# A change to a kernel

A Trainium2 kernel in Tile. Each change is traced through the code before it is run; then its result is given, and at the end why.

## The inputs

From the reference program:

~~~python
kernel_name = 'mk_sandwich_d2_jaxref_r8_917bb6'
~~~

The reference program's inputs, by name, type and shape:

~~~text
L0_attn_x: float32 [2, 1024, 256]
L0_attn_wq_codes: float32 [256, 2048]
L0_attn_wq_scales: float32 [8, 2048]
L0_attn_bq: float32 [2048]
L0_attn_wk_codes: float32 [256, 2048]
L0_attn_wk_scales: float32 [8, 2048]
L0_attn_bk: float32 [2048]
L0_attn_wv_codes: float32 [256, 2048]
L0_attn_wv_scales: float32 [8, 2048]
L0_attn_bv: float32 [2048]
L0_attn_wo_codes: float32 [2048, 256]
L0_attn_wo_scales: float32 [64, 256]
L0_attn_bo: float32 [256]
L0_ffn_gate_w: float32 [704, 256]
L0_ffn_up_w: float32 [704, 256]
L0_ffn_down_w: float32 [256, 704]
L0_ffn_gate_s: float32 [704]
L0_ffn_up_s: float32 [704]
L0_ffn_down_s: float32 [256]
L1_attn_w_attn: float32 [256, 768]
L1_attn_b_attn: float32 [768]
L1_attn_w_proj: float32 [256, 256]
L1_attn_b_proj: float32 [256]
L1_ffn_gate_w: float32 [16, 256]
L1_ffn_Wg: float32 [16, 256, 128]
L1_ffn_Wu: float32 [16, 256, 128]
L1_ffn_Wd: float32 [16, 128, 256]
L1_ffn_sWg: float32 [256, 256]
L1_ffn_sWu: float32 [256, 256]
L1_ffn_sWd: float32 [256, 256]
~~~

## The kernel

This version passes the check below. Parts that the changes do not touch are left out, as marked.

~~~python
import math
from contextlib import ExitStack
import concourse.bass as bass
import concourse.tile as tile
from concourse import mybir
from concourse.masks import make_identity
F32 = mybir.dt.float32
F16 = mybir.dt.float16
BF16 = mybir.dt.bfloat16
I32 = mybir.dt.int32
AF = mybir.ActivationFunctionType
ALU = mybir.AluOpType
AX = mybir.AxisListType
PSUM = bass.MemoryType.PSUM
DRAM = bass.MemoryType.DRAM
P = 128
B, T, D = 2, 1024, 256
NT = T // P
H0, HD0 = 16, 128
INTER = 704
NI = 6
H1, HD1 = 16, 16
E, IM, TOPK = 16, 128, 8
# ... lines 24 to 29 left out
class Net:
# ... lines 31 to 34 left out
    def rstd(self, var, eps, w):
        nc, sp = self.nc, self.small
# ... lines 37 to 43 left out
        t = sp.tile([P, NT], F32, name="rs_t")[:, :n]
        for _ in range(3):
            nc.vector.scalar_tensor_tensor(t, y, -0.5, y, op0=ALU.mult, op1=ALU.mult)
            nc.vector.tensor_mul(t, t, v)
            nc.vector.scalar_tensor_tensor(y, t, 1.5, y, op0=ALU.add, op1=ALU.mult)
        return y
    def stats(self, src, n):
        nc, sp = self.nc, self.small
        mv = sp.tile([P, NT, 2], F32, name="ln_mv")
        for i in range(n):
            st = sp.tile([P, 6], F32, name="ln_st")
            nc.vector.bn_stats(st, src(i))
            nc.vector.bn_aggr(mv[:, i, :], st)
        r = self.rstd(mv[:, :n, 1], EPS, n)
# ... lines 58 to 96 stand in the diff
            nc.vector.tensor_scalar(
# ... lines 98 to 109 stand in the diff
        nc.vector.scalar_tensor_tensor(dst_lo, src, scale, dst_hi, op0=ALU.mult, op1=ALU.subtract)
    def setup(self, ctx):
        nc, tc = self.nc, self.tc
        self.const = ctx.enter_context(tc.tile_pool(name="const", bufs=1))
        self.small = ctx.enter_context(tc.tile_pool(name="small", bufs=4))
        self.work = ctx.enter_context(tc.tile_pool(name="work", bufs=1))
        self.dram = ctx.enter_context(tc.tile_pool(name="dram", bufs=2, space=DRAM))
        self.pss = ctx.enter_context(tc.tile_pool(name="pss", bufs=2, space=PSUM))
        self.psa = ctx.enter_context(tc.tile_pool(name="psa", bufs=2, space=PSUM))
        self.psp = ctx.enter_context(tc.tile_pool(name="psp", bufs=2, space=PSUM))
        c = self.const
        self.ident_f = c.tile([P, P], F32, name="ident32")
# ... lines 122 to 127 stand in the diff
        self.pre = {}
        todo = []
        for name, src, scale in (("wa", self.wa_in, WS1), ("wp", self.wp_in, WS1), ("eg", self.eg_in, WSM),
                                 ("eu", self.eu_in, WSM), ("ed", self.ed_in, WSM)):
            n = src.shape[1]
            d = self.dram.tile([P, 2, n], F16, name="pre_" + name, bufs=1)
# ... lines 134 to 141 stand in the diff
                todo.append(f)
        return todo
    def l0_setup(self):
# ... lines 145 to 147 left out
        self.bv16 = c.tile([P, 2, H0], F16, name="bv16")
# ... lines 149 to 151 left out
        s = self.work.tile([8, 256], F32, name="sel_f", tag="w_s")
# ... lines 153 to 158 left out
        self.wg = {}
    def l0_dequant(self, dst, codes, sc):
        nc = self.nc
        ps = self.psp.tile([P, 512], F32, name="psp")
        for k in range(2):
            nc.tensor.matmul(ps[:, 256 * k : 256 * k + 256], self.sel[:, k * P : (k + 1) * P],
                             sc, start=True, stop=True)
        nc.vector.tensor_mul(dst, codes, ps.rearrange("p (k f) -> p k f", k=2))
# ... lines 167 to 175 stand in the diff
        cs = w.tile([P, 2, 3, 256], F32, name="w_c")
        ss = w.tile([8, 3, 256], F32, name="w_s")
        sb = w.tile([8, 3, 256], BF16, name="w_b")
        nc.sync.dma_start(cs, self.wqkv_c[pair].rearrange("k p n f -> p k n f"))
        nc.sync.dma_start(ss, self.wqkv_s[pair])
        nc.vector.tensor_copy(sb, ss)
        for n, dst in enumerate((g["k"], g["q"], g["v"])):
            self.l0_dequant(dst[:, :, sl], cs[:, :, n, :], sb[:, n, :])
    def l0_wo(self, pair):
        nc, w = self.nc, self.work
# ... lines 186 to 188 left out
        nc.sync.dma_start(cs, self.wo_c[pair * 256 : pair * 256 + 256, :].rearrange("(k p) f -> p k f", p=P))
        nc.sync.dma_start(ss, self.wo_s[pair * 8 : pair * 8 + 8, :])
        nc.vector.tensor_copy(sb, ss)
        n = 2 * (pair % 2)
        self.l0_dequant(self.wg[pair // 2]["o"][:, n : n + 2, :], cs, sb)
    def l0_bias(self):
        nc = self.nc
        ps = self.psp.tile([P, 512], F32, name="psp")
        for h in range(H0):
# ... lines 198 to 205 stand in the diff
        nc.sync.dma_start(d, row)
        nc.sync.dma_start(self.bo_bc, d.to_broadcast([P, D]))
    def l0_qk(self, st, which, c):
        nc = self.nc
        h = st["h"]
        g, hs = self.wg[h // 4], slice((h % 4) * P, (h % 4) * P + P)
        w, bias, dst = ((g["q"], self.bqkv[:, 0, h : h + 1], st["q"]), (g["k"], self.bqkv[:, 1, h : h + 1], st["k"]))[which]
        ps = self.psp.tile([P, 512], F32, name="psp")
# ... lines 214 to 220 stand in the diff
                                       op0=ALU.add, op1=ALU.subtract)
    def l0_v(self, st, t4):
        nc = self.nc
        h = st["h"]
# ... lines 225 to 235 stand in the diff
        sl = slice(4 * t4, 4 * t4 + 4)
        nc.scalar.copy(v[:, 0, sl, :], pv)
        nc.vector.tensor_sub(v[:, 1, sl, :], pv, v[:, 0, sl, :])
    def l0_soft(self, st, qt):
        nc = self.nc
        q, k = st["q"], st["k"]
        ps = self.pss.tile([P, T], F32, name="pss")
        qs = slice(qt * P, (qt + 1) * P)
        order = [(0, 0, 0), (0, 1, 0), (0, 0, 1), (0, 1, 1), (1, 0, 0), (1, 0, 1)]
        for a, bb, c in order:
            sl = slice(c * 512, c * 512 + 512)
            nc.tensor.matmul(ps[:, sl], q[:, a, qs], k[:, bb, sl],
# ... lines 248 to 250 left out
        nc.vector.reduce_max(nm, ps, axis=AX.X)
        nb = self.small.tile([P, 1], F32, name="nb")
        nc.vector.tensor_scalar(nb, nm, -sc, LN64, op0=ALU.mult, op1=ALU.add)
        e = self.new_e()
        ch = st["ch"][qt // 4]
        nc.scalar.activation(e, ps, AF.Exp, bias=nb, scale=sc, accum_out=ch["sum"][:, qt % 4 : qt % 4 + 1])
        hl = self.new_hl().rearrange("p (a k) -> p a k", a=2)
        nc.scalar.copy(hl[:, 0, :], e)
        if qt % 8 in (1, 4, 7):
            nc.vector.tensor_sub(hl[:, 1, :], e, hl[:, 0, :])
        else:
            nc.gpsimd.tensor_sub(hl[:, 1, :], e, hl[:, 0, :])
# ... lines 263 to 269 stand in the diff
            nc.vector.reciprocal(s, s)
            rd = self.dram.tile([4, P], F32, name="rd", bufs=4)
            nc.sync.dma_start(rd.rearrange("t p -> p t"), s)
            nc.sync.dma_start(ch["r"], rd.rearrange("t p -> (t p)").unsqueeze(0).to_broadcast([P, 512]))
    def l0_av(self, st, c, part):
        nc = self.nc
        ch = st["ch"][c // 2]
        if c % 2 == 0 and part == 0:
            ch["ps"] = self.psa.tile([P, 512], F32, name="psa")
        o = (c % 2) * 256
        ps, PT, v = ch["ps"][:, o : o + 256], st["PT"][c], st["v"]
        for kt in range(4 * part, 4 * part + 4):
            for n, (a, bb) in enumerate(((0, 0), (0, 1), (1, 0))):
                nc.tensor.matmul(ps, v[:, a, kt, :], PT[:, 8 * bb + kt, :],
                                 start=(kt == 0 and n == 0), stop=(kt == 7 and n == 2))
        if part == 1 and c % 2 == 1:
            t = self.work.tile([P, 512], F32, name="ot", bufs=1)
            nc.vector.tensor_mul(t, ch["ps"], ch["r"])
            OT = st["OT"]
            h4 = st["h"] % 4
            sl = slice(c // 2 * 512, c // 2 * 512 + 512)
            nc.scalar.copy(OT[:, h4, 0, sl], t)
            nc.gpsimd.tensor_sub(OT[:, h4, 1, sl], t, OT[:, h4, 0, sl])
    def l0_out(self, st, g, t2):
        nc = self.nc
        OT, y = st["OT"], self.l0_y
        ps = self.psp.tile([P, 512], F32, name="psp")
        for i in range(2):
            t = 2 * t2 + i
            for h4 in range(4):
                for j in range(2):
                    nc.tensor.matmul(ps[:, 256 * i : 256 * i + 256], OT[:, h4, j, t * P : (t + 1) * P],
                                     self.wg[g]["o"][:, h4, :],
                                     start=(h4 == 0 and j == 0), stop=(h4 == 3 and j == 1))
        pv = ps.rearrange("p (t f) -> p t f", t=2)
        y = y[t2 // 2]
        t2 = (t2, t2 % 2)
        ys = y[:, 2 * t2[1] : 2 * t2[1] + 2, :]
        if g == 0:
            nc.vector.tensor_scalar(ys, pv, 1.0 / 64, None, op0=ALU.mult)
        else:
            nc.vector.scalar_tensor_tensor(ys, pv, 1.0 / 64, ys, op0=ALU.mult, op1=ALU.add)
# ... lines 312 to 331 stand in the diff
            if h % 4 == 0:
                st["OT"] = self.l0p.tile([P, 4, 2, T], F16, name="OT", bufs=1)
            else:
                st["OT"] = heads[-1]["OT"]
            heads.append(st)
# ... lines 337 to 355 left out
        todo, out_todo = [], []
        for s in range(n + 12):
            if s < n:
                b, h, qt = steps[s]
# ... lines 360 to 367 left out
            if 0 <= a < n:
                b, h, qt = steps[a]
                self.l0_av(heads[a // 8], qt // 2, qt % 2)
                if h % 4 == 3 and qt == 7:
# ... lines 372 to 375 left out
                    out_todo = [lambda g=h // 4, t2=t2, st=heads[a // 8]: self.l0_out(st, g, t2) for t2 in range(4)]
            if s < n:
                if qt_of(s) == 1 and s // 8 + 1 < n // 8:
                    todo = proj_pieces(s // 8 + 1)
                if todo:
                    todo.pop(0)()
            if out_todo and not (h == H0 - 1 and s % 2 and s < n):
                out_todo.pop(0)()
            filler(s)
    def ffn_weights(self):
        nc, c = self.nc, self.ffp
        self.fg = c.tile([P, 2, INTER], BF16, name="fg")
        self.fu = c.tile([P, 2, INTER], BF16, name="fu")
# ... lines 389 to 399 stand in the diff
                nc.sync.dma_start(t[:r, sl], self.fdT[(3 * k + i) * P : (3 * k + i) * P + r, :])
                nc.gpsimd.tensor_copy(self.fd[:r, 3 * k + i, :], t[:r, sl])
        gs = c.tile([P, NI], F32, name="gs")
        us = c.tile([P, NI], F32, name="us")
        for src, dst in ((self.gate_s, gs), (self.up_s, us)):
            nc.sync.dma_start(dst[:, 0:5], src[0 : 5 * P].rearrange("(k p) -> p k", p=P))
            nc.sync.dma_start(dst[0:64, 5:6], src[5 * P : INTER].unsqueeze(1))
        self.gh = c.tile([P, NI], F32, name="gh")
        self.gu = c.tile([P, NI], F32, name="gu")
        for rows, cols in ((P, slice(0, 5)), (64, slice(5, 6))):
            nc.vector.tensor_scalar(self.gh[:rows, cols], gs[:rows, cols], 0.5, None, op0=ALU.mult)
            nc.vector.scalar_tensor_tensor(self.gu[:rows, cols], gs[:rows, cols], 8.0, us[:rows, cols],
                                           op0=ALU.mult, op1=ALU.mult)
        self.ds_bc = c.tile([P, D], F32, name="ds_bc")
        nc.sync.dma_start(self.ds_bc, self.down_s.unsqueeze(0).to_broadcast([P, D]))
        nc.vector.tensor_scalar(self.ds_bc, self.ds_bc, 1.0 / 16, None, op0=ALU.mult)
# ... lines 416 to 437 stand in the diff
            nc.scalar.activation(th, pg, AF.Tanh, scale=self.gh[:rows, i : i + 1])
            nc.vector.scalar_tensor_tensor(th, th, 1.0, pg, op0=ALU.add, op1=ALU.mult)
            nc.vector.scalar_tensor_tensor(th, pu, self.gu[:rows, i : i + 1], th, op0=ALU.mult, op1=ALU.mult)
            h = st["h"]
            nc.scalar.copy(h[:rows, i, 0, :], th)
            nc.gpsimd.tensor_sub(h[:rows, i, 1, :], th, h[:rows, i, 0, :])
        def down(c):
            if c % 2 == 0:
                st["y"] = self.new_y()
            ps = self.psp.tile([P, 512], F32, name="psp")
            for t in range(2):
                for i in range(NI):
                    rows = P if i < 5 else 64
                    for j in range(2):
                        nc.tensor.matmul(ps[:, 256 * t : 256 * t + 256],
                                         st["h"][:rows, i, j, t * P : (t + 1) * P], self.fd[:rows, i, :],
                                         start=(i == 0 and j == 0), stop=(i == NI - 1 and j == 1))
            pv = ps.rearrange("p (t f) -> p t f", t=2)
            t2 = c % 2
# ... lines 457 to 464 stand in the diff
        return todo
    def l1_weights(self):
        nc, p, c = self.nc, self.work, self.const
        self.wa16 = p.tile([P, 2, 2, 3 * D], F16, name="wa16", tag="w_c")
        self.wp16 = p.tile([P, 2, 2, D], F16, name="wp16", tag="w_s")
        for src, dst in ((self.pre["wa"], self.wa16), (self.pre["wp"], self.wp16)):
            nc.sync.dma_start(dst.rearrange("p a k f -> p a (k f)"), src)
        bqk = c.tile([P, 4], F32, name="bqk")
        nc.sync.dma_start(bqk, self.ba[0 : 2 * D].rearrange("(m p) -> p m", p=P))
        nc.vector.tensor_scalar(bqk, bqk, WS1, None, op0=ALU.mult)
        self.bqk = bqk
        bv = c.tile([P, 2], F32, name="l1_bv")
        nc.sync.dma_start(bv, self.ba[2 * D : 3 * D].rearrange("(m p) -> p m", p=P))
        bv16 = c.tile([P, 2, 2], F16, name="l1_bv16")
        self.split_w(bv16[:, 0, :], bv16[:, 1, :], bv, WS1)
        ps = self.psp.tile([P, 512], F32, name="psp")
        n = 0
        for k in range(2):
            for a, w in ((0, 0), (0, 1), (1, 0)):
# ... lines 484 to 497 stand in the diff
        self.mask = c.tile([P, P], BF16, name="mask")
# ... lines 499 to 550 stand in the diff
            pv = ps.rearrange("p (t h d) -> p t h d", t=4, h=8)
# ... lines 552 to 559 stand in the diff
        units = []
        for i in range(NT):
            if i < 4:
# ... lines 563 to 566 left out
        sums, ys, live = {}, {}, {}
        def soft(u):
            i, hs = units[u]
            if hs[0] == 0:
                sums[i] = self.small.tile([P, 8], F32, name="l1_sum", bufs=3)
            nh, w = len(hs), (i + 1) * P
            ps = self.pss.tile([P, T], F32, name="pss")
            pv = ps.rearrange("p (n k) -> p n k", n=nh)[:, :, :w]
            for n, h in enumerate(hs):
# ... lines 576 to 583 stand in the diff
            nm = self.small.tile([P, 2], F32, name="l1_nm")
            nc.vector.reduce_max(nm[:, :nh], pv, axis=AX.X)
            nb = self.small.tile([P, 2], F32, name="l1_nb")
            nc.vector.tensor_scalar(nb[:, :nh], nm[:, :nh], -sc, LN64, op0=ALU.mult, op1=ALU.add)
            e = self.new_e()
            ev = e[:, : nh * w].rearrange("p (n k) -> p n k", n=nh)
            for n, h in enumerate(hs):
                nc.scalar.activation(ev[:, n, :], pv[:, n, :], AF.Exp, bias=nb[:, n : n + 1], scale=sc,
                                     accum_out=sums[i][:, h : h + 1])
            hl = self.new_hl()
            hv = hl[:, : 2 * nh * w].rearrange("p (a x) -> p a x", a=2)
# ... lines 595 to 605 left out
            PT = live["PT"][:, 16 * (u % 2) : 16 * (u % 2) + 16, :]
            nc.sync.dma_start_transpose(out=PT[:, : 2 * nh * (i + 1), :], in_=hl[:, : 2 * nh * w])
            live[u] = PT
        def av(u):
            i, hs = units[u]
            PT = live.pop(u)
# ... lines 612 to 616 left out
            for n, h in enumerate(hs):
                for kt in range(n1):
                    last = h == 7 and kt == i
# ... lines 620 to 625 left out
        def fin(i):
# ... lines 627 to 633 left out
            hl = self.small.tile([P, 2, P], F16, name="l1_yhl", bufs=2)
            nc.scalar.copy(hl[:, 0, :], yf)
            nc.gpsimd.tensor_sub(hl[:, 1, :], yf, hl[:, 0, :])
            if m == 0:
                dst = yT[:, :, i * P : (i + 1) * P]
            else:
                dst = self.small.tile([P, 2, P], F16, name="l1_yT1", bufs=2)
# ... lines 641 to 644 left out
        todo = []
        for u in range(len(units) + LAG):
            def f(u=u):
                if u < len(units):
                    soft(u)
                if u >= LAG:
                    av(u - LAG)
            todo.append(f)
        return todo
    def l1_proj(self, b, i, yT):
# ... lines 655 to 657 left out
        for kt in range(2):
            for a, w in ((0, 0), (0, 1), (1, 0)):
                nc.tensor.matmul(pp[:, :D], yT[kt][:, a, :], self.wp16[:, w, kt, :],
                                 start=(n == 0), stop=(n == 5))
                n += 1
        if i % 4 == 0:
            self.l1_yl = self.new_y()
# ... lines 665 to 671 stand in the diff
        self.eu = c.tile([P, 2, NE, 2, P], F16, name="eu")
        self.rg = c.tile([P, 2, 2, E], F16, name="rg")
        t = p.tile([P, 2, E], F32, name="rg_st", bufs=1)
# ... lines 675 to 677 left out
        nc.sync.dma_start(self.eu.rearrange("p a e k f -> p a (e k f)"), self.pre["eu"])
    def moe(self, b, ne):
# ... lines 680 to 693 stand in the diff
                                         start=(n == 0), stop=(n == 5))
                        n += 1
            sg = p.tile([P, 4, E], F32, name="sg", bufs=1)
            sgf = sg.rearrange("p t e -> p (t e)")
            nc.scalar.activation(sgf, ps[:, : 4 * E], AF.Tanh, scale=0.5 / WSM)
            nc.vector.tensor_scalar(sgf, sgf, 0.5, 0.5, op0=ALU.mult, op1=ALU.add)
            m8 = p.tile([P, 4, TOPK], F32, name="m8", bufs=1)
            rest = p.tile([P, 4, E], F32, name="rest", bufs=1)
            for t in range(4):
                nc.vector.max(out=m8[:, t, :], in_=sg[:, t, :])
                nc.vector.match_replace(out=rest[:, t, :], in_to_replace=m8[:, t, :], in_values=sg[:, t, :],
                                        imm_value=0.0)
            nc.vector.tensor_sub(sg, sg, rest)
            s = p.tile([P, 4], F32, name="s8", bufs=1)
            nc.vector.tensor_reduce(s, m8, axis=AX.X, op=ALU.add)
            nc.vector.tensor_scalar(s, s, 1e-6, None, op0=ALU.add)
            nc.vector.reciprocal(s, s)
            for t in range(4):
                nc.vector.tensor_scalar(sg[:, t, :], sg[:, t, :], s[:, t : t + 1], 2.5,
                                        op0=ALU.mult, op1=ALU.mult)
# ... lines 714 to 720 stand in the diff
            st["d", hf] = d
        def comb(c, g):
            d = st["d", c // 2]
            cb = p.tile([P, 2, 256], F32, name="cb", bufs=3)
            o = (c % 2) * 256
# ... lines 726 to 733 stand in the diff
                ps = self.pss.tile([P, T], F32, name="pss").rearrange("p (n f) -> p n f", n=2)
            for i in range(ne):
                for o, w in ((0, self.eg), (256, self.eu)):
                    n = 0
                    for kt in range(2):
                        for a, x in ((0, 0), (0, 1), (1, 0)):
                            nc.tensor.matmul(ps[:, i, o : o + 256], w[:, a, e0 + i, kt, :], xT[:, 2 * x + kt, sl],
# ... lines 741 to 743 left out
            if ne == 1:
                th = p.tile([P, 1, 256], F32, name="m_t", bufs=3)
                h = p.tile([P, 2, 1, 256], F16, name="m_h", bufs=3)
# ... lines 747 to 751 left out
            nc.vector.scalar_tensor_tensor(th, pu, 1.0 / 16, th, op0=ALU.mult, op1=ALU.mult)
            if e0 < E:
                g = e0 // 2
                nc.gpsimd.tensor_mul(th, th, st["cb", c, g][:, e0 % 2 : e0 % 2 + ne, :])
            nc.scalar.copy(h[:, 0, :, :], th)
# ... lines 757 to 759 left out
        def down(c, e):
            if e == 0:
                st["py", c] = self.psa.tile([P, 512], F32, name="psa")
                for z in range(2):
                    nc.tensor.matmul(st["py", c][:, 256 * z : 256 * z + 256], self.zero[:, :P], self.zero,
# ... lines 765 to 771 stand in the diff
            for t in range(2):
                for a, w in ((0, 0), (0, 1), (1, 0)):
                    nc.tensor.matmul(py[:, 256 * t : 256 * t + 256], h[:, a, t * P : (t + 1) * P],
                                     st["wd"][:, w, e % 2, :], start=False,
                                     stop=(e == NE - 1 and t == 1 and a == 1), skip_group_check=True)
            if e == NE - 1:
                if c % 2 == 0:
                    st["y"] = self.new_y()
                y = st["y"]
                t2 = c % 2
# ... lines 782 to 788 stand in the diff
        for n in range(len(seq) + LAG):
            def f(n=n):
                if n < len(seq):
                    c, e = seq[n]
                    if c % 2 == 0 and e == 0:
                        start(c // 2)
                        comb(c, 0)
                        comb(c, 1)
                    if e < 12 and e % 2 == 0:
                        comb(c, e // 2 + 2)
                    elif e in (12, 14) and c % 2 == 0:
                        comb(c + 1, e // 2 - 6)
                    unit(c, e, ne)
                if n >= LAG:
                    c, e = seq[n - LAG]
                    for i in range(ne):
                        down(c, e + i)
            todo.append(f)
# ... lines 807 to 813 stand in the diff
        nc, tc = self.nc, self.tc
# ... lines 815 to 822 stand in the diff
            def at(s, fs, step=1):
                for n, f in enumerate(fs):
                    side.setdefault(s + n * step, []).append(f)
            last = B * H0 * 8
            qkv, st = {}, {}
            at(30, [self.ffn_weights])
# ... lines 829 to 838 stand in the diff
            def weave(main, sides):
                pos = [0] * len(sides)
                for i, f in enumerate(main):
                    f()
                    for k, (fs, lo, hi) in enumerate(sides):
                        while pos[k] < len(fs) and (i + 1 - lo) * len(fs) >= (pos[k] + 1) * (hi - lo):
                            fs[pos[k]]()
                            pos[k] += 1
                for k, (fs, lo, hi) in enumerate(sides):
                    for f in fs[pos[k] :]:
                        f()
            yT = {}
            def attn(b, m):
                if m == 0:
# ... lines 853 to 871 stand in the diff
            if self.stop != "x4":
                self.dump()
def qt_of(s):
    return s % 8
def _lay_out(a):
    import numpy as np
    d = {"x_in": a["L0_attn_x"]}
    def heads(n, rows):
        w = [np.asarray(a[f"L0_attn_{k}_{n}"]) for k in ("wk", "wq", "wv")]
        return np.stack([x.reshape(rows, H0 // 2, 256) for x in w], 2).transpose(1, 0, 2, 3)
    d["wqkv_c"] = heads("codes", D).reshape(H0 // 2, 2, P, 3, 256)
    d["wqkv_s"] = heads("scales", 8)
    d["wo_c"], d["wo_s"], d["bo"] = a["L0_attn_wo_codes"], a["L0_attn_wo_scales"], a["L0_attn_bo"]
    d["bqkv_in"] = np.stack([np.asarray(a[f"L0_attn_{k}"]).reshape(H0, P) for k in ("bq", "bk", "bv")]).transpose(2, 0, 1)
    for n, k in (("fgT", "gate_w"), ("fuT", "up_w"), ("fdT", "down_w")):
        d[n] = np.asarray(a[f"L0_ffn_{k}"]).T
    for k in ("gate_s", "up_s", "down_s"):
        d[k] = a[f"L0_ffn_{k}"]
    def split(w):
        return np.asarray(w).reshape(2, P, -1).transpose(1, 0, 2).reshape(P, -1)
    d["wa_in"], d["wp_in"] = split(a["L1_attn_w_attn"]), split(a["L1_attn_w_proj"])
    d["ba"], d["bp"] = a["L1_attn_b_attn"], a["L1_attn_b_proj"]
    d["rgT"] = np.asarray(a["L1_ffn_gate_w"]).T
    for n, k in (("eg_in", "Wg"), ("eu_in", "Wu")):
        w = np.asarray(a[f"L1_ffn_{k}"])
        s = np.asarray(a[f"L1_ffn_s{k}"]).reshape(D, 2, IM).transpose(1, 0, 2)
        d[n] = np.concatenate([w, s]).reshape(NE, 2, P, IM).transpose(2, 0, 1, 3).reshape(P, -1)
    w = np.concatenate([np.asarray(a["L1_ffn_Wd"]), np.asarray(a["L1_ffn_sWd"]).reshape(2, IM, D)])
    d["ed_in"] = w.transpose(1, 0, 2).reshape(P, -1)
    return {k: np.ascontiguousarray(v) for k, v in d.items()}
def kernel(**inputs):
# ... lines 903 to 906 left out
    for n, a in _lay_out(inputs).items():
        arrays[f"in_{n}"] = a
        args[n] = nc.dram_tensor(f"in_{n}", a.shape, mybir.dt.from_np(a.dtype), kind="ExternalInput").ap()
# ... lines 910 to 914 left out
~~~

## The check

Each version is built for the chip and then run in the instruction-level simulator with its race detector on. The run must end, and the outputs must be finite and agree with the reference within bounds. A version can fail by a data race, a semaphore race, a deadlock, NaN or inf, wrong values, a read of memory that it has not written, or a refusal by the build. The simulator fills memory that was never written with NaN and refuses most reads of bytes that still belong to an earlier tile. Tile gives a tile its slot at its first write; tiles of one tag take their slots in the order in which the code first writes them, while other ready work may be reordered; a deadlock over slots is found when the kernel is built.

## Change 1, to the kernel above

~~~diff
--- before.py
+++ after.py
@@ -58,39 +58,48 @@
         return mv, r
     def rows(self, ap, half):
         return ap[half * 512 : half * 512 + 512, :].rearrange("(t p) d -> p t d", p=P)
-    def ln_T(self, b, half, xT):
+    def ln_T(self, layer, b, half, x):
         nc, sp = self.nc, self.work
-        x = sp.tile([P, 4, D], F32, name="xs", bufs=2)
-        nc.sync.dma_start(x, self.rows(self.x[b, half], 0))
+        xT = self.xT[layer, b, half] = sp.tile([P, 4, 512], F16, name="xT", bufs=4)
         mv, r = self.stats(lambda i: x[:, i, :], 4)
-        for i2 in range(2):
-            xn = sp.tile([P, 2, D], F32, name="ln_xn")
-            hl = sp.tile([P, 2, 2, D], F16, name="ln_hl")
-            for ii in range(2):
-                i = 2 * i2 + ii
-                nc.vector.tensor_scalar(
-                    xn[:, ii, :], x[:, i, :], mv[:, i, 0:1], r[:, i : i + 1],
-                    op0=ALU.subtract, op1=ALU.mult,
-                )
-            nc.scalar.copy(hl[:, :, 0, :], xn)
-            nc.gpsimd.tensor_sub(hl[:, :, 1, :], xn, hl[:, :, 0, :])
-            for ii in range(2):
-                t = 4 * half + 2 * i2 + ii
-                nc.sync.dma_start_transpose(
-                    out=xT[:, :, t * P : (t + 1) * P],
-                    in_=hl[:, ii, :, :].rearrange("p a d -> p (a d)"),
-                )
+        for i in range(4):
+            xn = sp.tile([P, D], F32, name="ln_xn", bufs=2)
+            hl = sp.tile([P, 2, D], F16, name="ln_hl", bufs=2)
+            nc.vector.tensor_scalar(xn, x[:, i, :], mv[:, i, 0:1], r[:, i : i + 1],
+                                    op0=ALU.subtract, op1=ALU.mult)
+            nc.scalar.copy(hl[:, 0, :], xn)
+            if layer == 0 and b == 0:
+                nc.vector.tensor_sub(hl[:, 1, :], xn, hl[:, 0, :])
+            else:
+                nc.gpsimd.tensor_sub(hl[:, 1, :], xn, hl[:, 0, :])
+            nc.sync.dma_start_transpose(out=xT[:, :, i * P : (i + 1) * P], in_=hl.rearrange("p a d -> p (a d)"))
+    def ln_first(self, b):
+        for half in range(2):
+            x = self.new_y()
+            self.nc.sync.dma_start(x, self.rows(self.x[b, half], 0))
+            self.ln_T(0, b, half, x)
     def new_y(self):
         return self.work.tile([P, 4, D], F32, name="y4", bufs=3)
+    def extra(self, pool, **n):
+        self.more = (pool, n)
+        self.turn = {}
+    def _new(self, name, shape, dtype, bufs):
+        pool, n = self.more
+        k = self.turn.get(name, 0)
+        self.turn[name] = k + 1
+        m = n.get(name, 0)
+        if k % (bufs + m) < bufs:
+            return self.work.tile(shape, dtype, name=name, bufs=bufs)
+        return pool.tile(shape, dtype, name=name, tag=name + "_x", bufs=m)
     def new_e(self):
-        return self.work.tile([P, T], F32, name="e", bufs=3)
+        return self._new("e", [P, T], F32, 3)
     def new_hl(self):
-        return self.work.tile([P, 2 * T], F16, name="hl", bufs=3)
+        return self._new("hl", [P, 2 * T], F16, 3)
     def new_PT(self):
-        return self.work.tile([P, 16, 256], F16, name="PT", bufs=3)
-    def ln_add(self, b, half, y, out=None):
+        return self._new("PT", [P, 16, 256], F16, 3)
+    def ln_add(self, layer, b, half, y):
         nc, sp = self.nc, self.work
-        x = sp.tile([P, 4, D], F32, name="xs", bufs=2)
+        x = sp.tile([P, 4, D], F32, name="xr", bufs=1)
         nc.sync.dma_start(x, self.rows(self.x[b, half], 0))
         mv, r = self.stats(lambda i: y[:, i, :], 4)
         for i in range(4):
@@ -98,12 +107,13 @@
                 y[:, i, :], y[:, i, :], mv[:, i, 0:1], r[:, i : i + 1],
                 op0=ALU.subtract, op1=ALU.mult,
             )
-        nc.gpsimd.tensor_add(y, y, x)
-        if out is None:
+            nc.gpsimd.tensor_add(y[:, i, :], y[:, i, :], x[:, i, :])
+        if layer < 3:
             self.x[b, half] = self.dram.tile([4 * P, D], F32, name="x_d", bufs=4)
             nc.sync.dma_start(self.rows(self.x[b, half], 0), y)
+            self.ln_T(layer + 1, b, half, y)
         else:
-            nc.sync.dma_start(self.rows(out[b], half), y)
+            nc.sync.dma_start(self.rows(self.out[b], half), y)
     def split_w(self, dst_hi, dst_lo, src, scale):
         nc = self.nc
         nc.scalar.activation(dst_hi, src, AF.Copy, scale=scale)
@@ -122,6 +132,7 @@
         make_identity(nc, self.ident_f)
         self.zero = c.tile([P, 256], BF16, name="zero")
         nc.gpsimd.memset(self.zero, 0.0)
+        self.xT = {}
         self.x = {(b, h): self.x_in[b, 512 * h : 512 * h + 512, :] for b in range(B) for h in range(2)}
     def presplit(self):
         nc = self.nc
@@ -134,8 +145,8 @@
             self.pre[name] = d
             for c in range(0, n, 512):
                 def f(src=src, d=d, c=c, scale=scale):
-                    t = self.work.tile([P, 512], F32, name="xs_w", tag="xs", bufs=2)
-                    hl = self.work.tile([P, 2, 512], F16, name="hl_w", tag="ln_hl")
+                    t = self.work.tile([P, 512], F32, name="st_w", tag="st")
+                    hl = self.work.tile([P, 2, 512], F16, name="hl_w")
                     nc.sync.dma_start(t, src[:, c : c + 512])
                     self.split_w(hl[:, 0, :], hl[:, 1, :], t, scale)
                     nc.sync.dma_start(d[:, :, c : c + 512], hl)
@@ -167,9 +178,11 @@
     def l0_weights(self, pair):
         nc, w = self.nc, self.work
         if pair % 2 == 0:
-            t = w.tile([P, 8, 512], BF16, name="wg", bufs=4)
-            g = dict(k=t[:, 0:2, :], q=t[:, 2:4, :], v=t[:, 4:6, :],
-                     o=t[:, 6:8, :].rearrange("p a (h f) -> p (a h) f", h=2))
+            pool, kw = (w, dict(tag="wg", bufs=6)) if pair < 6 else (self.l0p, dict(tag="wg_l", bufs=2))
+            t = pool.tile([P, 4, 512], BF16, name="wg_kq", **kw)
+            t2 = pool.tile([P, 4, 512], BF16, name="wg_vo", **kw)
+            g = dict(k=t[:, 0:2, :], q=t[:, 2:4, :], v=t2[:, 0:2, :],
+                     o=t2[:, 2:4, :].rearrange("p a (h f) -> p (a h) f", h=2))
             self.wg[pair // 2] = g
         g = self.wg[pair // 2]
         sl = slice((pair % 2) * 256, (pair % 2) * 256 + 256)
@@ -198,8 +211,8 @@
             for j in range(2):
                 nc.tensor.matmul(ps[0:1, 0:D], self.bv16[:, j, h : h + 1], self.wg[h // 4]["o"][:, h % 4, :],
                                  start=(h == 0 and j == 0), stop=(h == H0 - 1 and j == 1))
-        row = self.work.tile([1, D], F32, name="bo_row", tag="xs", bufs=2)
-        bo = self.work.tile([1, D], F32, name="bo_in_t", tag="xs", bufs=2)
+        row = self.work.tile([1, D], F32, name="bo_row", tag="st")
+        bo = self.work.tile([1, D], F32, name="bo_in_t", tag="st")
         nc.sync.dma_start(bo, self.bo.unsqueeze(0))
         nc.vector.tensor_add(row, bo, ps[0:1, 0:D])
         d = self.dram.tile([1, D], F32, name="bo_d", bufs=1)
@@ -214,7 +227,7 @@
         sl = slice(c * 512, c * 512 + 512)
         for kt in range(2):
             for j in range(2):
-                nc.tensor.matmul(ps, w[:, kt, hs], st["xT"][:, 2 * j + kt, sl],
+                nc.tensor.matmul(ps, w[:, kt, hs], self.xT[0, st["b"], c][:, 2 * j + kt, :],
                                  start=(kt == 0 and j == 0), stop=(kt == 1 and j == 1))
         nc.scalar.activation(dst[:, 0, sl], ps, AF.Identity, bias=bias)
         nc.vector.scalar_tensor_tensor(dst[:, 1, sl], ps, bias, dst[:, 0, sl],
@@ -225,11 +238,10 @@
         v = st["v"]
         ps = self.psp.tile([P, 512], F32, name="psp")
         for i in range(4):
-            t = 4 * t4 + i
             for kt in range(2):
                 for j in range(2):
                     nc.tensor.matmul(ps[:, P * i : P * i + P],
-                                     st["xT"][:, 2 * j + kt, t * P : (t + 1) * P],
+                                     self.xT[0, st["b"], t4][:, 2 * j + kt, i * P : (i + 1) * P],
                                      self.wg[h // 4]["v"][:, kt, (h % 4) * P : (h % 4) * P + P],
                                      start=(kt == 0 and j == 0), stop=(kt == 1 and j == 1))
         pv = ps.rearrange("p (t f) -> p t f", t=4)
@@ -263,7 +275,7 @@
         qq = (qt % 2) * P
         if qt % 2 == 0:
             st["PT"].append(self.new_PT())
-        nc.sync.dma_start_transpose(out=st["PT"][qt // 2][:, :, qq : qq + P], in_=hl.rearrange("p a k -> p (a k)"))
+        self.mark = nc.sync.dma_start_transpose(out=st["PT"][qt // 2][:, :, qq : qq + P], in_=hl.rearrange("p a k -> p (a k)"))
         if qt % 4 == 3:
             s = self.small.tile([P, 4], F32, name="s64")
             nc.vector.tensor_scalar(s, ch["sum"], 1.0 / 64, None, op0=ALU.mult)
@@ -312,20 +324,15 @@
         if g == 3:
             nc.gpsimd.tensor_add(ys, ys, self.bo_bc.unsqueeze(1).to_broadcast([P, 2, D]))
         if g == 3 and t2[1] == 1:
-            self.ln_add(st["b"], t2[0] // 2, y)
+            self.ln_add(0, st["b"], t2[0] // 2, y)
     def l0_attn(self, filler):
         heads = []
         steps = [(b, h, qt) for b in range(B) for h in range(H0) for qt in range(8)]
         n = len(steps)
-        xTs = {}
-        def xT(b):
-            if b not in xTs:
-                xTs[b] = self.work.tile([P, 4, T], F16, name="xT", bufs=2)
-                for hf in range(2):
-                    self.ln_T(b, hf, xTs[b])
-            return xTs[b]
         def new_head(b, h):
-            st = dict(b=b, h=h, xT=xT(b), ch=[], PT=[])
+            if h == 0:
+                self.ln_first(b)
+            st = dict(b=b, h=h, ch=[], PT=[])
             st["q"] = self.l0p.tile([P, 2, T], F16, name="q", bufs=2)
             st["k"] = self.l0p.tile([P, 2, T], F16, name="k", bufs=2)
             st["v"] = self.work.tile([P, 2, 8, P], F16, name="v", bufs=2)
@@ -389,11 +396,11 @@
         self.fd = c.tile([P, NI, D], BF16, name="fd")
         for src, dst in ((self.fgT, self.fg), (self.fuT, self.fu)):
             for k in range(2):
-                t = self.work.tile([P, INTER], F32, name="ff_st", tag="xs", bufs=2)
+                t = self.work.tile([P, INTER], F32, name="ff_st", tag="st")
                 nc.sync.dma_start(t, src[k * P : (k + 1) * P, :])
                 nc.gpsimd.tensor_copy(dst[:, k, :], t)
         for k in range(2):
-            t = self.work.tile([P, 3 * D], F32, name="ff_st", tag="xs", bufs=2)
+            t = self.work.tile([P, 3 * D], F32, name="ff_st", tag="st")
             for i in range(3):
                 r = P if 3 * k + i < 5 else 64
                 sl = slice(i * D, i * D + D)
@@ -416,22 +423,18 @@
     def ffn(self, b):
         nc = self.nc
         st = {}
-        def start():
-            st["xT"] = self.work.tile([P, 4, T], F16, name="xT", bufs=2)
-            self.ln_T(b, 0, st["xT"])
-        def start2():
-            self.ln_T(b, 1, st["xT"])
         def gu(c, i):
             if i == 0:
                 st["h"] = self.ffw.tile([P, NI, 2, 256], F16, name="ff_h")
             rows = P if i < 5 else 64
-            sl = slice(c * 256, c * 256 + 256)
+            sl = slice((c % 2) * 256, (c % 2) * 256 + 256)
+            xT = self.xT[1, b, c // 2]
             isl = slice(i * P, i * P + rows)
             ps = self.psp.tile([P, 512], F32, name="psp")
             for o, w in ((0, self.fg), (256, self.fu)):
                 for kt in range(2):
                     for j in range(2):
-                        nc.tensor.matmul(ps[:rows, o : o + 256], w[:, kt, isl], st["xT"][:, 2 * j + kt, sl],
+                        nc.tensor.matmul(ps[:rows, o : o + 256], w[:, kt, isl], xT[:, 2 * j + kt, sl],
                                          start=(kt == 0 and j == 0), stop=(kt == 1 and j == 1))
             pg, pu = ps[:rows, 0:256], ps[:rows, 256:512]
             th = self.ffw.tile([P, 256], F32, name="ff_t", bufs=2)[:rows]
@@ -457,8 +460,8 @@
             nc.vector.tensor_mul(st["y"][:, 2 * t2 : 2 * t2 + 2, :], pv,
                                  self.ds_bc.unsqueeze(1).to_broadcast([P, 2, D]))
             if t2 == 1:
-                self.ln_add(b, c // 2, st["y"])
-        todo = [start, start2]
+                self.ln_add(1, b, c // 2, st["y"])
+        todo = []
         for c in range(4):
             todo += [lambda c=c, i=i: gu(c, i) for i in range(NI)]
             todo += [lambda c=c: down(c)]
@@ -484,14 +487,14 @@
                 nc.tensor.matmul(ps[0:1, 0:D], bv16[:, a, k : k + 1], self.wp16[:, w, k, :],
                                  start=(n == 0), stop=(n == 5))
                 n += 1
-        row = self.work.tile([1, D], F32, name="bp_row", tag="xs", bufs=2)
+        row = self.work.tile([1, D], F32, name="bp_row", tag="st")
         nc.sync.dma_start(row, self.bp.unsqueeze(0))
         nc.vector.scalar_tensor_tensor(row, ps[0:1, 0:D], 1.0 / (WS1 * WS1), row, op0=ALU.mult, op1=ALU.add)
         d = self.dram.tile([1, D], F32, name="bp_d", bufs=1)
         nc.sync.dma_start(d, row)
         self.bp_bc = c.tile([P, D], F32, name="bp_bc")
         nc.sync.dma_start(self.bp_bc, d.to_broadcast([P, D]))
-        m = self.work.tile([P, P], F32, name="mask_f", tag="xs", bufs=2)
+        m = self.work.tile([P, P], F32, name="mask_f", tag="st")
         nc.gpsimd.memset(m, 0.0)
         nc.gpsimd.affine_select(out=m, in_=m, pattern=[[-1, P]], compare_op=ALU.is_ge, fill=NEG,
                                 base=0, channel_multiplier=1)
@@ -499,52 +502,42 @@
         nc.vector.tensor_copy(self.mask, m)
         self.ident = c.tile([P, P], BF16, name="ident")
         nc.vector.tensor_copy(self.ident, self.ident_f)
-    def l1_start(self, b, hf):
-        if hf == 0:
-            self.l1_xT = self.work.tile([P, 4, T], F16, name="xT", bufs=2)
-        self.ln_T(b, hf, self.l1_xT)
     def l1_qkv(self, b, m):
         nc, p = self.nc, self.work
         st = {}
         def qk(which, c):
+            n = "qk"[which]
             if c == 0:
-                st["sq"] = p.tile([P, 2, T], F16, name="l1_sq", tag="e", bufs=3)
-                n = "qs" if which == 0 else "ks"
-                st[n] = p.tile([P, 4, T], F16, name=n, tag="wg", bufs=4)
-                st["d"] = self.dram.tile([3, P, T], F16, name="l1_d", bufs=2)
-            xT, sq, d = self.l1_xT, st["sq"], st["d"]
+                st["d" + n] = self.dram.tile([2, 3, P, 512], F16, name="l1_d", bufs=4)
+            sq = p.tile([P, 2, 512], F16, name="l1_sq", tag="hl_w", bufs=1)
+            st[n, c] = p.tile([P, 4, 512], F16, name="l1_" + n, tag="wg", bufs=6)
+            d = st["d" + n][c]
             ps = self.psp.tile([P, 512], F32, name="psp")
             col = which * D + m * P
-            sl = slice(c * 512, c * 512 + 512)
-            n = 0
+            k = 0
             for kt in range(2):
                 for w, x in ((0, 0), (0, 1), (1, 0)):
-                    nc.tensor.matmul(ps, self.wa16[:, w, kt, col : col + P], xT[:, 2 * x + kt, sl],
-                                     start=(n == 0), stop=(n == 5))
-                    n += 1
+                    nc.tensor.matmul(ps, self.wa16[:, w, kt, col : col + P], self.xT[2, b, c][:, 2 * x + kt, :],
+                                     start=(k == 0), stop=(k == 5))
+                    k += 1
             bias = self.bqk[:, 2 * which + m : 2 * which + m + 1]
-            nc.scalar.activation(sq[:, 0, sl], ps, AF.Identity, bias=bias)
-            nc.vector.scalar_tensor_tensor(sq[:, 1, sl], ps, bias, sq[:, 0, sl], op0=ALU.add, op1=ALU.subtract)
-            if c == 1:
-                parts = (0, 1, 0) if which == 0 else (0, 0, 1)
-                dst = st["qs"] if which == 0 else st["ks"]
-                for i, a in enumerate(parts):
-                    nc.sync.dma_start(d[i], sq[:, a, :])
-                for g in range(2):
-                    for i in range(3):
-                        r0 = 64 * g + 16 * i
-                        nc.sync.dma_start(dst[r0 : r0 + 16, :, :],
-                                          d[i, 64 * g : 64 * g + 64, :].rearrange("(j r) t -> r j t", r=16))
+            nc.scalar.activation(sq[:, 0, :], ps, AF.Identity, bias=bias)
+            nc.vector.scalar_tensor_tensor(sq[:, 1, :], ps, bias, sq[:, 0, :], op0=ALU.add, op1=ALU.subtract)
+            for i, a in enumerate((0, 1, 0) if which == 0 else (0, 0, 1)):
+                nc.sync.dma_start(d[i], sq[:, a, :])
+            for g in range(2):
+                nc.sync.dma_start(
+                    st[n, c][64 * g : 64 * g + 48, :, :],
+                    d[:, 64 * g : 64 * g + 64, :].rearrange("i (j r) t -> i r j t", r=16))
         def vv(t4):
             if t4 == 0:
                 st["v"] = p.tile([P, 8, 8, 32], F16, name="v1", tag="v", bufs=2)
             ps = self.psp.tile([P, 512], F32, name="psp")
             for i in range(4):
-                t = 4 * t4 + i
                 n = 0
                 for kt in range(2):
                     for x, w in ((0, 0), (0, 1), (1, 0)):
-                        nc.tensor.matmul(ps[:, P * i : P * i + P], self.l1_xT[:, 2 * x + kt, t * P : (t + 1) * P],
+                        nc.tensor.matmul(ps[:, P * i : P * i + P], self.xT[2, b, t4][:, 2 * x + kt, i * P : (i + 1) * P],
                                          self.wa16[:, w, kt, 2 * D + m * P : 2 * D + m * P + P],
                                          start=(n == 0), stop=(n == 5))
                         n += 1
@@ -552,8 +545,10 @@
             v = st["v"][:, 4 * t4 : 4 * t4 + 4, :, :]
             nc.scalar.copy(v[:, :, :, 0:16], pv)
             nc.vector.tensor_sub(v[:, :, :, 16:32], pv, v[:, :, :, 0:16])
-        todo = [lambda which=which, c=c: qk(which, c) for which in range(2) for c in range(2)]
-        todo += [lambda t4=t4: vv(t4) for t4 in range(2)]
+        todo = []
+        for c in range(2):
+            todo += [lambda which=which, c=c: qk(which, c) for which in (1, 0)]
+            todo.append(lambda c=c: vv(c))
         return todo, st
     def l1_attn(self, b, m, st, yT):
         nc, p = self.nc, self.work
@@ -576,8 +571,8 @@
                 r0, j = 64 * (h // 4), h % 4
                 for k0 in range(0, w, 512):
                     k1 = min(k0 + 512, w)
-                    nc.tensor.matmul(pv[:, n, k0:k1], st["qs"][r0 : r0 + 48, j, i * P : (i + 1) * P],
-                                     st["ks"][r0 : r0 + 48, j, k0:k1], start=True, stop=(k1 != w),
+                    nc.tensor.matmul(pv[:, n, k0:k1], st["q", i // 4][r0 : r0 + 48, j, (i % 4) * P : (i % 4 + 1) * P],
+                                     st["k", k0 // 512][r0 : r0 + 48, j, 0 : k1 - k0], start=True, stop=(k1 != w),
                                      skip_group_check=True)
                 nc.tensor.matmul(pv[:, n, w - P : w], self.ident, self.mask, start=False, stop=True,
                                  skip_group_check=True)
@@ -665,7 +660,7 @@
         nc.vector.scalar_tensor_tensor(self.l1_yl[:, i % 4, :], pp[:, :D], 1.0 / (WS1 * WS1), self.bp_bc,
                                        op0=ALU.mult, op1=ALU.add)
         if i % 4 == 3:
-            self.ln_add(b, i // 4, self.l1_yl)
+            self.ln_add(2, b, i // 4, self.l1_yl)
     def moe_weights(self):
         nc, c, p = self.nc, self.moec, self.moep
         self.eg = c.tile([P, 2, NE, 2, P], F16, name="eg")
@@ -680,14 +675,11 @@
         nc, p = self.nc, self.moep
         st = {}
         def start(hf):
-            if hf == 0:
-                st["xT"] = self.work.tile([P, 4, T], F16, name="xT", bufs=2)
-            xT = st["xT"]
-            self.ln_T(b, hf, xT)
+            xT = self.xT[3, b, hf]
             ps = self.psp.tile([P, 512], F32, name="psp")
             for t in range(4):
                 n = 0
-                tok = slice((4 * hf + t) * P, (4 * hf + t + 1) * P)
+                tok = slice(t * P, (t + 1) * P)
                 for kt in range(2):
                     for x, w in ((0, 0), (0, 1), (1, 0)):
                         nc.tensor.matmul(ps[:, E * t : E * t + E], xT[:, 2 * x + kt, tok], self.rg[:, w, kt, :],
@@ -714,7 +706,7 @@
             pt = self.psp.tile([P, 512], F32, name="psp")
             for t in range(4):
                 nc.tensor.transpose(pt[:E, t * P : (t + 1) * P], sg[:, t, :], self.ident_f)
-            cT = self.work.tile([E, 512], F32, name="cT", tag="xs", bufs=2)
+            cT = self.work.tile([E, 512], F32, name="cT", tag="st")
             nc.vector.tensor_copy(cT, pt[:E, :])
             d = self.dram.tile([E, 512], F32, name="cT_d", bufs=2)
             nc.sync.dma_start(d, cT)
@@ -726,8 +718,8 @@
             nc.sync.dma_start(cb, d[2 * g : 2 * g + 2, o : o + 256].unsqueeze(0).to_broadcast([P, 2, 256]))
             st["cb", c, g] = cb
         def unit(c, e0, ne):
-            xT = st["xT"]
-            sl = slice(c * 256, c * 256 + 256)
+            xT = self.xT[3, b, c // 2]
+            sl = slice((c % 2) * 256, (c % 2) * 256 + 256)
             if ne == 1:
                 ps = self.psp.tile([P, 512], F32, name="psp").rearrange("p (n f) -> p n f", n=1)
             else:
@@ -765,7 +757,7 @@
                                      start=(z == 0), stop=False, skip_group_check=True)
             py = st["py", c]
             if e % 2 == 0:
-                st["wd"] = p.tile([P, 2, 2, D], F16, name="wd", bufs=3)
+                st["wd"] = p.tile([P, 2, 2, D], F16, name="wd", bufs=2)
                 nc.sync.dma_start(st["wd"].rearrange("p a e f -> p a (e f)"),
                                   self.pre["ed"][:, :, e * D : (e + 2) * D])
             h = st.pop(("h", c, e))
@@ -782,7 +774,7 @@
                 nc.vector.tensor_scalar(y[:, 2 * t2 : 2 * t2 + 2, :], py.rearrange("p (t f) -> p t f", t=2),
                                         1.0 / (512 * WSM), None, op0=ALU.mult)
                 if t2 == 1:
-                    self.ln_add(b, c // 2, y, out=self.out)
+                    self.ln_add(3, b, c // 2, y)
         seq = [(c, e) for c in range(4) for e in range(0, NE, ne)]
         LAG = 2
         todo = []
@@ -807,7 +799,7 @@
         return todo
     def dump(self):
         for (b, h), ap in self.x.items():
-            t = self.work.tile([P, 4, D], F32, name="xs", bufs=2)
+            t = self.new_y()
             self.nc.sync.dma_start(t, self.rows(ap, 0))
             self.nc.sync.dma_start(self.rows(self.out[b], h), t)
     def run(self):
@@ -815,8 +807,10 @@
         with ExitStack() as ctx:
             self.setup(ctx)
             right = ctx.enter_context(ExitStack())
-            self.l0p = right.enter_context(tc.tile_pool(name="l0p", bufs=2, side="right"))
             self.ffp = right.enter_context(tc.tile_pool(name="ffp", bufs=1, side="right"))
+            l0 = right.enter_context(ExitStack())
+            self.l0p = l0.enter_context(tc.tile_pool(name="l0p", bufs=2, side="right"))
+            self.extra(None)
             self.ffw = self.ffp
             self.l0_setup()
             side = {}
@@ -829,10 +823,15 @@
             at(34, self.presplit(), 2)
             at(last // 2 + 18, self.ffn(0), 2)
             at(last - 60, [self.l1_weights])
-            at(last - 40, [lambda: self.l1_start(0, 0), lambda: self.l1_start(0, 1)], 4)
             qkv[0, 0], st[0, 0] = self.l1_qkv(0, 0)
             at(last - 12, qkv[0, 0], 2)
-            self.l0_attn(lambda s: [f() for f in side.pop(s, [])])
+            def filler(s):
+                fs = side.pop(s, [])
+                if fs:
+                    with tc.issue_after(self.mark.ins if hasattr(self.mark, "ins") else self.mark):
+                        for f in fs:
+                            f()
+            self.l0_attn(filler)
             for s in sorted(side):
                 for f in side[s]:
                     f()
@@ -853,19 +852,23 @@
                     yT[b] = self.work.tile([P, 2, T], F16, name="l1_yT", bufs=1)
                 return self.l1_attn(b, m, st[b, m], yT[b])
             def free_right():
+                self.extra(None)
                 right.close()
                 self.moec = ctx.enter_context(tc.tile_pool(name="moec", bufs=1, side="right"))
                 self.moep = ctx.enter_context(tc.tile_pool(name="moep", bufs=2, side="right"))
                 self.moe_weights()
+                self.extra(self.moep, hl=1)
+            l0.close()
+            l1x = right.enter_context(tc.tile_pool(name="l1x", bufs=1, side="right"))
+            self.extra(l1x, e=2, hl=3, PT=2)
             qkv[0, 1], st[0, 1] = self.l1_qkv(0, 1)
-            weave(attn(0, 0), [(self.ffn(1), 0, 44), (qkv[0, 1], 30, 48)])
+            weave(attn(0, 0), [(self.ffn(1), 0, 44), (qkv[0, 1], 24, 40)])
             free_right()
             qkv[1, 0], st[1, 0] = self.l1_qkv(1, 0)
             qkv[1, 1], st[1, 1] = self.l1_qkv(1, 1)
             moe0 = self.moe(0, 1)
-            weave(attn(0, 1), [([lambda: self.l1_start(1, 0), lambda: self.l1_start(1, 1)], 0, 10),
-                               (qkv[1, 0], 30, 48), (moe0[:8], 34, 50)])
-            weave(attn(1, 0), [(moe0[8:40], 0, 50), (qkv[1, 1], 30, 48)])
+            weave(attn(0, 1), [(qkv[1, 0], 24, 40), (moe0[:8], 34, 50)])
+            weave(attn(1, 0), [(moe0[8:40], 0, 50), (qkv[1, 1], 24, 40)])
             weave(attn(1, 1), [(moe0[40:], 0, 50)])
             for f in self.moe(1, 2):
                 f()
~~~

### Trace

**Step 1. The hunks, in order.**
- `ln_T`: takes `x` from the caller; one `xT` tile [P,4,512] F16 per (layer, b, half), `bufs=4`; `ln_xn` and `ln_hl` get `bufs=2`. New `ln_first` loads into tag `y4`. `_new` rotates `e`, `hl`, `PT` over an extra pool.
- `ln_add`: `x` goes to tag `xr`; the add is per row block; `ln_T(layer+1)` runs on `y`.
- `setup`: `self.xT` dict.
- `presplit`: tags `st` and `hl_w`, no `bufs`.
- `l0_weights`: `wg` split in two [P,4,512] tiles; `bufs=6`; pairs 6 and 7 use `l0p`, tag `wg_l`.
- `l0_bias`: `row` and `bo` move from tag `xs`, `bufs=2`, to tag `st`, no `bufs`.
- `l0_qk`, `l0_v`, `ffn`, `moe`: read `self.xT[layer, b, half]`.
- `l0_soft`: `self.mark`.
- `ffn_weights`, `l1_weights`, `cT`: tag `st`.
- `l1_qkv`: per-half q and k tiles in `wg`, `sq` in `hl_w`, `l1_d` of shape [2,3,P,512], one 4-D DMA per group.
- `l1_attn`: indices into the per-half tiles.
- `down`: `wd` from 3 slots to 2.
- `run`: pool order, `issue_after`, `l1x`, weave ranges.

**Step 2. How many slots does tag `st` have?**
The pool is `tc.tile_pool(name="work", bufs=1)`. The old lines wrote `tag="xs", bufs=2`. The new lines write `tag="st"` and nothing more. Every printed user (`st_w`, `bo_row`, `bo_in_t`, `ff_st`, `bp_row`, `mask_f`, `cT`) omits `bufs`. The tag therefore has one slot, and two tiles of it cannot be alive together.

**Step 3. Does any instruction need two `st` tiles at once?**
The users, one at a time:
- `presplit`: `t` is loaded, then read by `split_w` into `hl` of tag `hl_w`. One `st` tile per trip, released after the two reads.
- `ffn_weights`: `t` is loaded, then read by `nc.gpsimd.tensor_copy`. One at a time.
- `l1_weights`: `row` is updated in place by `scalar_tensor_tensor(row, ps[0:1, 0:D], ..., row, ...)` and stored; `m` follows after it. These are sequential.
- `moe.start`: `cT` is written, then stored. One tile.
- `l0_bias`: two tiles, followed in step 4.

**Step 4. `l0_bias` run by hand.**
```
row = self.work.tile([1, D], F32, name="bo_row", tag="st")
bo = self.work.tile([1, D], F32, name="bo_in_t", tag="st")
nc.sync.dma_start(bo, self.bo.unsqueeze(0))
nc.vector.tensor_add(row, bo, ps[0:1, 0:D])
```
A slot is given at the first write. The first write is the DMA into `bo`, so `bo` takes the single slot. `row` is first written by `tensor_add`, which needs a slot for it. The slot frees only when `bo` is released, and the release depends on every accessor of `bo`. The last accessor of `bo` is that same `tensor_add`.

The add waits for a slot, the slot waits for the release of `bo`, and the release waits for the add. No reordering breaks the cycle, because one instruction holds both tiles. With `bufs=2` the old code gave `bo` one slot and `row` the other.

The call to `l0_bias` sits in lines left out. The printed `l0_out` reads `self.bo_bc` at `g == 3`, and the only printed writer of it is `nc.sync.dma_start(self.bo_bc, d.to_broadcast([P, D]))` in `l0_bias`, so the function is traced. This is a deadlock over slots, of the kind found at build.

**Step 5. Could a refusal come earlier, while tracing?**
- `hl_w`: [P,2,512] F16 in `presplit` with the pool default of 1, and `l1_sq` with `bufs=1`. Same shape, same count.
- `wg`: `bufs=6` in both places, and both tiles are 4·512·2 = 4096 bytes per partition. Six slots take 24 KiB against 4 × 8 KiB before.
- `self.extra(None)`: `m = 0`, so `k % 3 < 3` always holds and `pool.tile` is never reached.
- `tensor_sub` on VectorE with `xn` F32 and `hl` F16: both in SBUF, both start at partition 0.
- The new DMA: the destination is [48,4,512] and the source, after `"i (j r) t -> i r j t"`, is [3,16,4,512]. Element counts agree, 98,304 each, and partition `64g + 16i + r` matches the old `r0 = 64*g + 16*i`. The ranks differ, three against four. The Trainium skill does not say whether the builder accepts that, so a refusal here stays possible.
- `with tc.issue_after(self.mark...)`: the earliest printed entry is `at(30, ...)`, by which time `l0_soft` has set `self.mark`.
- Space: `l1x` adds 2·4 + 3·4 + 2·8 = 36 KiB after `l0.close()` frees at least `q`, `k` (2·4 KiB each), `OT` (16 KiB) and `wg_l` (8 KiB), 40 KiB for these four. The full total cannot be formed from the printed lines.

**Step 6. Is each `self.xT` key set before it is read?**
`last` = 2·16·8 = 256. Key (0,b,half) is set by `ln_first` in `new_head` at `h == 0`. Keys (1,0,·) are set by `l0_out` with `g == 3`, a few steps after step 128; `ffn(0)` now begins with `gu` at step 146. With one pop every second step at worst, four pieces need about eight steps, but the lag `a` is left out. Half 1 is first read at piece 14, step 174. `down(1)` is piece 13, step 172, and sets (2,0,0). `down(3)` is piece 27, step 200, and sets (2,0,1). `qkv[0,0]` starts at step 244, well after both.

**Step 7. Do four `xT` slots suffice?**
The order of first writes is (0,0,0), (0,0,1), (0,1,0), (0,1,1), then (1,0,0), which reuses the slot of (0,0,0), whose readers ended with head 15 of batch 0. (2,0,0) comes at step 172: alive are (0,1,0), (0,1,1), (1,0,1), and (1,0,0), last read by `gu(1,5)` at step 170, before `down(1)`. The slot is free in time. (1,1,·) take the slots of (0,1,·). In `weave(attn(0,0))`, (2,1,0) replaces (1,1,0) while (2,0,·) stay for `qkv[0,1]`. The count reaches four and does not exceed it on these trips.

**Step 8. `wg` in layer 1, and `wd`.**
Groups 0 to 2 hold six slots; their last reader for batch 1 is `l0_out` of head 11, near step 224 plus the lag. `qkv[0,0]` at step 244 takes four slots. `qkv[0,1]` wants four more from index 24 of the weave: three are free by then, and the fourth waits until `attn(0,0)` finishes with its tiles. `st["k",0]` is read until the last unit, `st["q",0]` only for `i < 4`. The fourth tile may wait to the end of that pass, which stalls only its DMAs if other work is reordered past them. `wd` is loaded at even `e` and read at `e` and `e+1`, so two slots cover it.

**Step 9. Indices in `l1_attn`.**
For `i = 5`, `w = 768`: `k0 = 0` reads `st["k",0][..., 0:512]`, `k0 = 512` reads `st["k",1][..., 0:256]`, and q comes from `st["q",1]` columns 128 to 256. Rows `r0 : r0+48` are those the DMA writes.

**Step 10. Weighing.**
The cycle in step 4 is certain on every schedule and follows from printed lines alone: one slot, two tiles, one instruction. A refusal over the DMA ranks or over space (step 5) would come first or alongside, but it is only possible. The `wg` pressure in step 8 would be the same kind of failure, later. The forecast is a deadlock over the `st` slot, reported when the kernel is built.

Verdict before the run: it deadlocks (chance of passing: 4 in 100).

### Result

The version deadlocked.

~~~text
DeadlockException: Deadlock detected!
Tile xr_6868 (needed by I-6869, InstDMACopy from kernel.py::103) is waiting for a slot of tag 'xr' (without tag= or offset=, a tile's tag is its name) of pool 'work' (bufs=1); all of that tag's slots are held by xr_6647.
Tile bo_row_6507 (needed by I-6510, InstTensorTensor from kernel.py::217) is waiting for a slot of tag 'st' of pool 'work' (bufs=1); all of that tag's slots are held by bo_in_t_6508.
Tile pss_7759 (needed by I-7760, InstMatmult from kernel.py::259) is waiting for a slot of tag 'pss' (without tag= or offset=, a tile's tag is its name) of pool 'pss' (bufs=2); all of that tag's slots are held by pss_7673, pss_7719.
If the tiles on a line above must be live at the same time, raise bufs= for their tag or give some of them another tag.
  line 914, in kernel: with tile.TileContext(nc, schedule_with_timeline_sim=True) as tc:
~~~

## Trying a fix

Step 4 found this fault. The `st` line is its cycle: `bo_row_6507`, needed by `tensor_add` I-6510, waits for the one slot that `bo_in_t_6508` holds. The `xr` and `pss` lines are likely stalled behind `bo_bc`. Adding in place, as `bp_row` does, needs only one tile.

~~~diff
--- before.py
+++ after.py
@@ -213,7 +213,6 @@
                                  start=(h == 0 and j == 0), stop=(h == H0 - 1 and j == 1))
         row = self.work.tile([1, D], F32, name="bo_row", tag="st")
-        bo = self.work.tile([1, D], F32, name="bo_in_t", tag="st")
-        nc.sync.dma_start(bo, self.bo.unsqueeze(0))
-        nc.vector.tensor_add(row, bo, ps[0:1, 0:D])
+        nc.sync.dma_start(row, self.bo.unsqueeze(0))
+        nc.vector.tensor_add(row, row, ps[0:1, 0:D])
         d = self.dram.tile([1, D], F32, name="bo_d", bufs=1)
         nc.sync.dma_start(d, row)
~~~

`row` takes the slot at its load, `tensor_add` rewrites it in place, and the store to `d` releases it, so no instruction holds two `st` tiles. No space is added and only one input lies in PSUM. The deadlock was raised as the context closed, after the whole kernel was traced, so ranks and space passed that stage. What may have been hidden is a second slot cycle, with `wg`, `xT` or `y4` the candidates; the counts in steps 7 and 8 hold, which favours a pass. Chance of passing: 77 in 100.

The patched version was refused by the build.

~~~text
ValueError: Unable to balance aps with more than 3 dims for APs l1_k_12378 and l1_d_12376 with shapes [48, 4, 1, 512] and [3, 16, 4, 512]; aps [[2048, 48], [512, 4], [1, 1], [1, 512]] and [[65536, 3], [512, 16], [8192, 4], [1, 512]]
  Generated at kernel.py:528
  line 913, in kernel: with tile.TileContext(nc, schedule_with_timeline_sim=True) as tc:
~~~

### A second try, on top of the first

The first fault is gone: the message names no slot, and its place is now the `l1_qkv` store at line 528, which the deadlock had hidden. It also shows that the first forecast was wrong to hold that the whole kernel had been traced. Step 5 left this refusal open. The destination `l1_k_12378` is [48, 4, 1, 512] and the source `l1_d_12376` is [3, 16, 4, 512]. Source steps 65536, 512, 8192 and 1 cannot merge: sixteen rows of 512 make 8192, not 65536. So four dimensions remain, and the builder balances three. The change set this off by folding the loop over `i` into one DMA. The repair must supply transfers of three dimensions; one per part `i` does, into rows `64g + 16i`, with the per-half tiles kept. The q tiles share these lines.

~~~diff
--- before.py
+++ after.py
@@ -526,7 +526,8 @@
                 nc.sync.dma_start(d[i], sq[:, a, :])
             for g in range(2):
-                nc.sync.dma_start(
-                    st[n, c][64 * g : 64 * g + 48, :, :],
-                    d[:, 64 * g : 64 * g + 64, :].rearrange("i (j r) t -> i r j t", r=16))
+                for i in range(3):
+                    r0 = 64 * g + 16 * i
+                    nc.sync.dma_start(st[n, c][r0 : r0 + 16, :, :],
+                                      d[i, 64 * g : 64 * g + 64, :].rearrange("(j r) t -> r j t", r=16))
         def vv(t4):
             if t4 == 0:
~~~

Each DMA now has [16, 4, 512] on both sides, the form that the kernel used before the change with 1024 columns. The six transfers per tile fill the same rows 0 to 47 and 64 to 111, so `l1_attn` reads only written data. No tile or space is added. The remaining risk is a slot cycle over `wg` or `y4` in layer 1. Chance of passing: 76 in 100.

The patched version passed the check.

The run confirms both edits together in the check; it was not run on a chip. Try 1 removed the slot deadlock and try 2 the refusal, which cures both. Given up is one transfer per group: three replace it. `bufs=2` on tag `st` was another place for the first, and was not run. Try 2 calls line 528 a "store", but it loads `l1_k_12378` from DRAM. Try 2 also faults try 1 for holding that the whole kernel had been traced, which the message does not show: "Generated at kernel.py:528" names where the DMA was written, and the error was raised at the same `with` line as the deadlock. What try 1 got wrong is that the ranks had passed. Try 1's "likely" links to `xr` and `pss` were not tested separately.

## Why change 1 failed

Tiles that must be live at the same time need as many slots in their tag; the first message states this rule. Before the change `bufs=2` on tag `xs` gave `row` and its input a slot each. The new lines left the pool default, `bufs=1`, for a pair that one add holds together.

The second fault has its own rule, given by the second message: the builder balances a DMA's two access patterns over at most three dimensions. Equal element counts are not enough; neighbouring dimensions have to merge until three remain. Before the change, the loop over `i` kept each transfer within that limit.

On a chip. The build stops while the instructions are being ordered, so no program exists and nothing reaches a chip.

The trace in hindsight. Step 4 decided the first failure, and its inference about the left-out call to `l0_bias` holds. Step 5 named the DMA ranks as a possible refusal, and that was the second fault. Step 10 put such a refusal "first or alongside", but it came only after the slot cycle was gone: the deadlock stopped the build before the DMA written at line 528 was balanced, so the first message could not vouch for that DMA. Step 10 also says that the cycle follows from printed lines alone, though the call to `l0_bias` is left out.

The patched version keeps four `xT` slots, six `wg` slots and two `wd` slots, which closes the doubts of steps 7 and 8 and the space doubt for the check. Steps 6 and 8 rested on the left-out lag. The `xr` and `pss` waits were not foreseen.

To carry over. When a change moves tiles to another tag or drops `bufs=`, take the slot count from the `bufs=` that the tag's tiles state, or from the pool default where they omit it, then look for any single instruction that reads one tile of that tag and first writes another: it needs two slots. When a change folds a loop of DMAs into one, write out the steps of both sides and check that at most three dimensions remain after merging. A deadlock message does not show that every traced instruction will build.
